# A change to a kernel

A Trainium2 kernel in raw Bass. Each change is traced through the code before it is run; then its result is given, and at the end why.

## The inputs

From the reference program:

~~~python
kernel_name = 'mk_conv_preact_d2_conv_nhwc768_c8d5a5'
~~~

The reference program's inputs, by name, type and shape:

~~~text
x: float32 [4, 32, 32, 768]
L0_conv_Wq: float32 [768, 768]
L0_conv_bq: float32 [768]
L0_conv_Wk: float32 [768, 768]
L0_conv_bk: float32 [768]
L0_conv_Wv: float32 [768, 768]
L0_conv_bv: float32 [768]
L0_conv_Wp: float32 [768, 768]
L0_conv_bp: float32 [768]
L0_conv_rel_h: float32 [63, 64]
L0_conv_rel_w: float32 [63, 64]
L1_conv_qkv_w: float32 [2304, 768]
L1_conv_out_w: float32 [768, 768]
~~~

## The kernel

This version passes the check below. Parts that the changes do not touch are left out, as marked.

~~~python
import concourse.bass as bass
from concourse import mybir
F32 = mybir.dt.float32
F32R = mybir.dt.float32r
ALU = mybir.AluOpType
ACT = mybir.ActivationFunctionType
AX = mybir.AxisListType
IMAGES, SIDE, CHANNELS, HEADS, LAYERS = 4, 32, 768, 12, 2
PHASES = IMAGES * LAYERS
TOKENS = SIDE * SIDE
HEAD_DIM = CHANNELS // HEADS
CT = CHANNELS // 128
PAIRS = HEADS // 2
QT = TOKENS // 128
HALF = TOKENS // 2
CHUNK = 256
QK_CHUNKS, V_CHUNKS, O_CHUNKS = 6, 3, 3
CHUNKS = QK_CHUNKS + V_CHUNKS + O_CHUNKS
TILES = 2 * CT
VN = V_CHUNKS * QT
GROUP = CHANNELS // 32
GROUP_SPAN = 3
EPS = 1e-5
# ... lines 24 to 26 left out
UNITS = (2 * QT, QT)
# ... lines 28 to 30 left out
SETS = 3
# ... lines 32 to 65 left out
def maxima_in_v(layer):
    return [V_MAX_FROM[layer] + int(V_MAX_EVERY[layer] * k) for k in range(UNITS[layer])]
def units_before(f, p):
    return sum(PAIRS * UNITS[g % 2] for g in range(f)) + p * UNITS[f % 2]
def unit_no(f, p, u):
    return units_before(f, p) + u + 1
def adds_before(f, p):
    return sum(PAIRS * ADDS[g % 2] for g in range(f)) + p * ADDS[f % 2]
def add_no(f, p, u):
    if f % 2:
        return adds_before(f, p) + u + 1
    return adds_before(f, p) + (u + 1 if u < 2 else u - 1)
EVERY_UNIT = [(f, p, u) for f in range(PHASES) for p in range(PAIRS) for u in range(UNITS[f % 2])]
def pair_no(f, p):
    return f * PAIRS + p + 1
# ... lines 81 to 86 stand in the diff
    def __init__(self, nc, at):
        self.nc, self.at = nc, at
    def put(self, name, shape, dtype=F32, at=None):
        size = 4
        for n in shape[1:]:
            size *= n
        where = self.at if at is None else at
        t = self.nc.alloc_sbuf_tensor_at(name, shape, dtype, offset=where)
        if at is None:
            self.at += (size + 31) // 32 * 32
        return t
def build(nc, x_in, w_in, bqk_in, bv_in, bp_in, rel_in, onehot_in, mask_in, group_src, ident_in,
          g_mem, x1_mem, y_out):
    blocks = group_blocks()
    m = Memory(nc, (nc.sbuf_base + 31) // 32 * 32)
    KB = 1024
    one = m.at
# ... lines 104 to 110 stand in the diff
    recip4 = m.put("recip4", [128, HALF], at=one + 46 * KB)
    two = m.at
    q_hi = m.put("q_hi", [128, CT, TOKENS], F32R)
    q_lo = m.put("q_lo", [128, CT, TOKENS], F32R)
    k_hi = m.put("k_hi", [128, CT, TOKENS], F32R)
    k_lo = m.put("k_lo", [128, CT, TOKENS], F32R)
    o_raw = m.put("o_raw", [128, CT, TOKENS], at=two + 48 * KB)
    recip = m.put("recip", [128, CT, TOKENS], at=two + 72 * KB)
    rel_raw = m.put("rel_raw", [128, 128], at=two)
    onehot_raw = m.put("onehot_raw", [128, TOKENS], at=two + 8 * KB)
    three = m.at
    v = m.put("v", [128, QT, CHANNELS])
    xr = m.put("xr", [128, CT, TOKENS], at=three)
    g = m.put("g", [128, G_SLOTS, 2, TOKENS], at=three)
    w_hi, w_lo, raw = [], [], []
    for s in range(2):
        w_hi.append(m.put(f"w_hi{s}", [128, CT, CHUNK], F32R))
        raw.append(m.put(f"raw{s}", [128, CT, CHUNK], at=m.at))
# ... lines 129 to 134 stand in the diff
        b_hi_raw.append(m.put(f"b_hi_raw{s}", [128, TOKENS], at=at))
        b_lo.append(m.put(f"b_lo{s}", [128, TOKENS], F32R, at=at + 4 * KB))
        b_lo_raw.append(m.put(f"b_lo_raw{s}", [128, TOKENS], at=at + 4 * KB))
    onehot = m.put("onehot", [128, TOKENS], F32R)
    ident = m.put("ident", [128, 128])
# ... lines 140 to 142 left out
    bqk = m.put("bqk", [128, TILES])
    bv = m.put("bv", [128, CT])
    bp = m.put("bp", [128, CT])
    bn = m.put("bn", [128, CT, 2, 6])
    mean_var = m.put("mean_var", [128, CT, 2])
    group_mv = m.put("group_mv", [128, CT, 2])
    shift2 = m.put("shift2", [128, 2, CT])
    variance = m.put("variance", [128, CT])
    power = m.put("power", [128, CT])
    rstd = m.put("rstd", [128, CT])
# ... lines 153 to 155 left out
    score = nc.alloc_psum_tensor("score", [128, 2, 2, HALF], F32)
    mx = nc.alloc_psum_tensor("mx", [128, 2, HALF], F32)
    head_out = nc.alloc_psum_tensor("head_out", [128, 2, HALF], F32)
# ... lines 159 to 165 left out
    xin_in, xr_in, x_spilled, y_sent = sems("xin_in", CT), sems("xr_in", CT), sem("x_spilled"), sem("y_sent")
    g_sent, bias_in, recip_in = sems("g_sent", G_SLOTS), sems("bias_in", SETS), sem("recip_in")
    bn_ok, mv_ok, gsum_ok, gmv_ok, shift_ok, shift2_ok = (sem(n) for n in (
        "bn_ok", "mv_ok", "gsum_ok", "gmv_ok", "shift_ok", "shift2_ok"))
    gshift_ok, var_ok, rstd_ok, normed = (sem(n) for n in ("gshift_ok", "var_ok", "rstd_ok", "normed"))
    a_hi_ok, a_lo_ok, w_hi_ok, w_lo_ok = (sem(n) for n in ("a_hi_ok", "a_lo_ok", "w_hi_ok", "w_lo_ok"))
    qk_mm, qk_hi_ok, qk_lo_ok = sem("qk_mm"), sem("qk_hi_ok"), sem("qk_lo_ok")
    g_mm, g_act, g_dve = sem("g_mm"), sem("g_act"), sem("g_dve")
    v_mm, v_ok, o_mm, o_ok = sem("v_mm"), sem("v_ok"), sem("o_mm"), sem("o_ok")
    turned, b_first, max_mm, max_ok, col_ok, shift_mm = (sem(n) for n in (
        "turned", "b_first", "max_mm", "max_ok", "col_ok", "shift_mm"))
    shifted, b_hi_ok, b_lo_ok = sem("shifted"), sem("b_hi_ok"), sem("b_lo_ok")
    score_ok, prob_ok, pv_done, added, acc_zero = (sem(n) for n in (
# ... lines 179 to 186 stand in the diff
            for dst, src in ((rel_raw, rel_in), (ident, ident_in), (onehot_raw, onehot_in),
                             (bqk, bqk_in), (bv, bv_in), (bp, bp_in)):
                sp.dma_start(dst[:], src).then_inc(const_in, 16)
            for i in range(CT):
                sp.dma_start(xin[:, i, :], x_in[0, :, i, :]).then_inc(xin_in[i], 16)
            sp.dma_start(group[:, :, :], group_src).then_inc(group_in, 16)
            def weights(f, c):
                if c == CHUNKS:
                    f, c = f + 1, 0
                if f == PHASES:
                    return
                if c >= 2:
                    if c - 2 < QK_CHUNKS:
                        sp.wait_ge(qk_mm, f * TILES + 2 * (c - 2) + 2)
                    elif c - 2 < QK_CHUNKS + V_CHUNKS:
                        sp.wait_ge(v_mm, f * VN + QT * (c - 2 - QK_CHUNKS + 1))
                    else:
                        sp.wait_ge(o_mm, f * TILES + 4 * (c - 2 - QK_CHUNKS - V_CHUNKS + 1))
                elif f:
                    sp.wait_ge(o_mm, f * TILES - 4 + 4 * c)
                sp.dma_start(raw[c % 2][:, :, :].rearrange("p a b -> p (a b)"), w_in[f % 2, c])\
                    .then_inc(raw_in[c % 2], 16)
            def send_g(f, p):
                n, s = f // 2 * 2 + p // G_SLOTS + 1, p % G_SLOTS
                sp.wait_ge(g_act, 2 * (f // 2 * PAIRS + p + 1))
                sp.wait_ge(g_dve, 2 * (f // 2 * PAIRS + p + 1))
                sp.dma_start(g_mem[p].rearrange("h r q -> r h q"), g[:, s, :, :]).then_inc(g_sent[s], 16)
                return n
            def load_bias(f, p):
                s = p % SETS
                if p >= SETS:
# ... lines 218 to 225 stand in the diff
                sp.wait_ge(g_sent[p % G_SLOTS], 16 * (f // 2 * 2 + p // G_SLOTS + 1))
                for h in range(2):
                    for part, dst in ((0, b_lo_raw[s]), (1, b_hi_raw[s])):
                        a = 64 * h + SIDE * part
                        band = bass.AP(g_mem[p].tensor, ((p * 2 + h) * 128 + 64 * part) * TOKENS,
                                       [[TOKENS, SIDE], [TOKENS + SIDE, SIDE], [1, SIDE]])
                        sp.dma_start(dst[a:a + SIDE, :].rearrange("p (i j) -> p i j", j=SIDE), band)\
                            .then_inc(bias_in[s], 16)
            def spread(f, p):
                sp.wait_ge(recip_ok, 2 * pair_no(f, p))
                for n in range(4):
                    for k in range(2):
                        a = 64 * (n // 2) + 32 * k
                        sp.dma_start(recip[a:a + 32, p, n % 2 * HALF:(n % 2 + 1) * HALF],
# ... lines 240 to 242 left out
            for f in range(PHASES):
                layer, image = f % 2, f // 2
# ... lines 245 to 269 left out
                last = PAIRS - 1
                sp.wait_ge(pv_done, unit_no(f, last, UNITS[layer] - 1))
                if layer == 1:
                    sp.wait_ge(x_spilled, 16 * CT * (image + 1))
# ... lines 274 to 278 left out
                sp.wait_ge(sum_mm, pair_no(f, last))
                if f + 1 < PHASES:
                    sp.dma_start(group[:, :, :], group_src).then_inc(group_in, 16)
                spread(f, last)
                if layer == 1 and f + 1 < PHASES:
                    for i in range(CT):
                        if i == CT - 1:
                            sp.wait_ge(recip_in, 128 * pair_no(f, last))
                        sp.dma_start(xin[:, i, :], x_in[image + 1, :, i, :]).then_inc(xin_in[i], 16)
# ... lines 288 to 291 left out
                for o in range(CT):
                    if o == 4:
                        weights(f, CHUNKS)
                    sp.wait_ge(o_ok, f * TILES + 2 * o + 2)
                    if layer == 0:
                        sp.dma_start(x1_mem[:, o, :], xr[:, o, :]).then_inc(x_spilled, 16)
                    else:
                        sp.dma_start(y_out[image, :, o, :], xr[:, o, :]).then_inc(y_sent, 16)
                if f + 1 < PHASES:
                    weights(f + 1, 1)
            sp.wait_ge(y_sent, 16 * CT * IMAGES)
# ... lines 303 to 310 stand in the diff
                for p in range(PAIRS):
                    for u in range(UNITS[layer]):
                        ug = units_before(f, p) + u
                        _, a, b = unit_at(layer, u)
                        now = prob[:, ug % P_SLOTS, :, 0:b - a]
                        before = adds_before(f, p)
                        if layer == 1:
                            if u == 0:
                                gp.wait_ge(sum_mm, pair_no(f, p) - 1)
                                if p == 0:
                                    gp.wait_ge(v_mm, (f + 1) * VN)
                                nc.gpsimd.memset(acc[:, :, :], 0.0).then_inc(acc_zero, 1)
                                gp.wait_ge(acc_zero, f // 2 * PAIRS + p + 1)
                            else:
                                gp.wait_ge(added, before + u)
                            gp.wait_ge(prob_ok, ug + 1)
                            nc.gpsimd.tensor_tensor(acc[:, :, a:b], acc[:, :, a:b], now,
                                                    ALU.add).then_inc(added, 1)
                        elif u >= 2:
                            gp.wait_ge(prob_ok, ug + 1)
                            if u < 4:
                                if u == 2 and pair_no(f, p) > 1:
                                    gp.wait_ge(sum_mm, pair_no(f, p) - 1)
                                with_ = prob[:, (ug - 2) % P_SLOTS, :, :]
                            else:
                                gp.wait_ge(added, before + u - 3)
                                with_ = acc[:, :, a:b]
                            nc.gpsimd.tensor_tensor(acc[:, :, a:b], with_, now, ALU.add).then_inc(added, 1)
# ... lines 339 to 341 left out
        def _(act):
            def weight_hi(f, c):
                n = f * CHUNKS + c
                act.wait_ge(raw_in[c % 2], 16 * (n // 2 + 1))
                nc.scalar.activation(w_hi[c % 2][:, :, :], raw[c % 2][:, :, :], ACT.Copy).then_inc(w_hi_ok, 1)
            def input_hi(f, i):
                act.wait_ge(normed, f * CT + i + 1)
                nc.scalar.activation(a_hi[:, i, :], xin[:, i, :], ACT.Copy).then_inc(a_hi_ok, 1)
# ... lines 350 to 364 left out
            def bias_hi(f, p):
                act.wait_ge(shifted, pair_no(f, p))
                s = p % SETS
                nc.scalar.activation(b_hi[s][:, :], b_lo_raw[s][:, :], ACT.Copy).then_inc(b_hi_ok, 1)
            def out_copy(f, p):
                act.wait_ge(pv_done, unit_no(f, p, UNITS[f % 2] - 1))
                nc.scalar.activation(o_raw[:, p, :], head_all, ACT.Copy).then_inc(out_copied, 1)
            def sums_copy(f, p):
                act.wait_ge(sum_mm, pair_no(f, p))
                if pair_no(f, p) > 1:
                    act.wait_ge(recip_ok, 2 * (pair_no(f, p) - 1))
                nc.scalar.activation(sums4[:, :], mx[:, 0, :], ACT.Copy).then_inc(sums_out, 1)
            def out_hi(f, p):
                act.wait_ge(scaled, pair_no(f, p))
# ... lines 379 to 382 left out
                    nc.scalar.activation(q_hi[:, p, :], o_raw[:, p, :], ACT.Copy).then_inc(o_hi_ok, 1)
            weight_hi(0, 0)
            for i in range(CT):
                input_hi(0, i)
# ... lines 387 to 393 stand in the diff
                    act.wait_ge(qk_mm, f * TILES + j + 1)
                    dst = q_hi if j < CT else k_hi
                    src = score[:, j % 2, :, :].rearrange("p a b -> p (a b)")
                    if layer == 0:
                        nc.scalar.activation(dst[:, j % CT, :], src, ACT.Identity,
# ... lines 399 to 406 stand in the diff
                        if image and p == 0:
                            act.wait_ge(y_sent, 16 * CT * image)
                        nc.scalar.activation(g[0:64, p % G_SLOTS, 0, :], mx_all[0:64, :],
                                             ACT.Copy).then_inc(g_act, 1)
# ... lines 411 to 414 left out
                    if j % 2 == 1 and j < TILES - 1:
                        weight_hi(f, j // 2 + 2)
                if layer == 0:
                    for s in range(G_SLOTS):
                        act.wait_ge(g_sent[s], 32 * (image + 1))
                else:
                    act.wait_ge(x_spilled, 16 * CT * (image + 1))
# ... lines 422 to 436 left out
                for p in range(PAIRS):
                    for u in range(UNITS[layer]):
                        ug = units_before(f, p) + u
                        _, a, b = unit_at(layer, u)
                        act.wait_ge(score_ok, ug + 1)
# ... lines 442 to 461 left out
                        else:
# ... lines 463 to 466 left out
                            if u == 6 and p < 2:
                                weight_hi(f, QK_CHUNKS + V_CHUNKS + p)
# ... lines 469 to 474 left out
                out_hi(f, PAIRS - 1)
                weight_hi(f, CHUNKS - 1)
                if layer == 1 and f + 1 < PHASES:
                    for i in range(CT):
# ... lines 479 to 486 stand in the diff
                dve.wait_ge(w_hi_ok, f * CHUNKS + c + 1)
                s = c % 2
                nc.vector.tensor_tensor(w_lo[s][:, :, :], raw[s][:, :, :], w_hi[s][:, :, :].bitcast(F32),
                                        ALU.subtract).then_inc(w_lo_ok, 1)
            nc.vector.memset(ones[:, :], 1.0).then_inc(const_ok, 1)
            nc.vector.memset(power[:, :], -0.5).then_inc(const_ok, 1)
# ... lines 493 to 496 left out
            nc.vector.tensor_tensor(rel_lo[:, :], rel_raw[:, :], rel_hi[:, :].bitcast(F32),
                                    ALU.subtract).then_inc(const_ok, 1)
            def statistics(f, i):
                src = xr[:, i, :] if f % 2 else xin[:, i, :]
# ... lines 501 to 529 stand in the diff
            def input_lo(f, i):
                dve.wait_ge(a_hi_ok, f * CT + i + 1)
                nc.vector.tensor_tensor(a_lo[:, i, :], xin[:, i, :], a_hi[:, i, :].bitcast(F32),
                                        ALU.subtract).then_inc(a_lo_ok, 1)
            def maximum(f, p, k):
                layer = f % 2
                t, part, a, b = max_at(layer, k)
                dve.wait_ge(max_mm, unit_no(f, p, k))
                nc.vector.reduce_max(max_part[:, t, part, :], mx[:, :, 0:b - a], AX.X).then_inc(max_ok, 1)
                if k < UNITS[layer] - 1:
                    return
                dve.wait_ge(max_ok, unit_no(f, p, k))
# ... lines 542 to 546 left out
            def shift(f, p):
                s = p % SETS
                dve.wait_ge(shift_mm, pair_no(f, p))
# ... lines 550 to 560 left out
            def invert(f, p, part):
                if part == 0:
                    dve.wait_ge(sums_out, pair_no(f, p))
                    if pair_no(f, p) > 1:
                        dve.wait_ge(recip_in, 128 * (pair_no(f, p) - 1))
                cols = slice(part * CHUNK, (part + 1) * CHUNK)
                nc.vector.reciprocal(recip4[:, cols], sums4[:, cols]).then_inc(recip_ok, 1)
            def normalise(f, p):
                dve.wait_ge(recip_in, 128 * pair_no(f, p))
                dve.wait_ge(out_copied, pair_no(f, p))
                nc.vector.tensor_tensor(o_raw[:, p, :], o_raw[:, p, :], recip[:, p, :],
                                        ALU.mult).then_inc(scaled, 1)
            def out_lo(f, p):
                dve.wait_ge(o_hi_ok, pair_no(f, p))
                if f % 2 == 0:
                    nc.vector.scalar_tensor_tensor(q_lo[:, p, :], o_raw[:, p, :], bv[:, p:p + 1],
                                                   q_hi[:, p, :].bitcast(F32), ALU.add,
                                                   ALU.subtract).then_inc(o_lo_ok, 1)
                else:
                    nc.vector.tensor_tensor(q_lo[:, p, :], o_raw[:, p, :], q_hi[:, p, :].bitcast(F32),
                                            ALU.subtract).then_inc(o_lo_ok, 1)
# ... lines 582 to 603 stand in the diff
                for j in range(TILES):
                    dve.wait_ge(qk_hi_ok, f * TILES + j + 1)
                    dst, hi = (q_lo, q_hi) if j < CT else (k_lo, k_hi)
                    src = score[:, j % 2, :, :].rearrange("p a b -> p (a b)")
                    if layer == 0:
                        nc.vector.scalar_tensor_tensor(dst[:, j % CT, :], src, bqk[:, j:j + 1],
                                                       hi[:, j % CT, :].bitcast(F32), ALU.add,
                                                       ALU.subtract).then_inc(qk_lo_ok, 1)
# ... lines 612 to 619 stand in the diff
                        if image and p == 0:
                            dve.wait_ge(y_sent, 16 * CT * image)
                        nc.vector.tensor_copy(g[0:64, p % G_SLOTS, 1, :], head_all[0:64, :])\
                            .then_inc(g_dve, 1)
                        nc.vector.tensor_copy(
                            g[64:128, p % G_SLOTS, 1, :].rearrange("p (w h) -> p w h", h=SIDE),
                            head_all[64:128, :].rearrange("p (h w) -> p w h", w=SIDE)).then_inc(g_dve, 1)
                    if j % 2 == 1 and j < TILES - 1:
                        weight_lo(f, j // 2 + 2)
                weight_lo(f, QK_CHUNKS + 1)
                for k in range(UNITS[layer]):
                    maximum(f, 0, k)
                    if k == (3, 0)[layer]:
                        weight_lo(f, QK_CHUNKS + 2)
# ... lines 634 to 636 left out
                for p in range(PAIRS):
# ... lines 638 to 660 left out
                    if layer == 1 and p < 2:
                        weight_lo(f, QK_CHUNKS + V_CHUNKS + p)
                    if layer == 1 and p:
                        invert(f, p - 1, 1)
                last = PAIRS - 1
                if layer == 1:
                    normalise(f, last - 1)
                    out_lo(f, last - 1)
                invert(f, last, 0)
# ... lines 670 to 714 stand in the diff
            def split_product(out, w, a, first, last):
# ... lines 716 to 738 stand in the diff
                if n:
                    pe.wait_ge(g_act, 2 * n)
                    pe.wait_ge(g_dve, 2 * n)
                for half in range(2):
                    cols = slice(half * HALF, (half + 1) * HALF)
                    for k, (r, q) in enumerate(((rel_hi, q_hi), (rel_hi, q_lo), (rel_lo, q_hi))):
                        for h, out in enumerate((mx, head_out)):
                            last = nc.tensor.matmul(out[:, half, :], r[rows_of(h), :], q[rows_of(h), p, cols],
                                                    start=(k == 0), stop=(k == 2))
                last.then_inc(g_mm, 1)
            sums_issued, shifts_issued, maxima_issued = [0], [0], [0]
            def maximum(f, p, k):
                s = p % SETS
                t, _, a, b = max_at(f % 2, k)
                if k == 0:
                    pe.wait_ge(b_first, pair_no(f, p))
                    if shifts_issued[0]:
                        pe.wait_ge(shifted, shifts_issued[0])
                if sums_issued[0]:
                    pe.wait_ge(sums_out, sums_issued[0])
# ... lines 759 to 765 left out
                for h in range(2):
                    last = nc.tensor.matmul(mx[:, h, 0:b - a], b_hi[s][rows_of(h), queries],
                                            onehot[rows_of(h), a:b], start=False, stop=True)
                last.then_inc(max_mm, 1)
            def shift(f, p):
                pe.wait_ge(col_ok, pair_no(f, p))
                if sums_issued[0]:
                    pe.wait_ge(sums_out, sums_issued[0])
                for t in range(QT):
                    for h in range(2):
                        last = nc.tensor.matmul(mx_all[rows_of(h), t * 128:(t + 1) * 128],
                                                max_col[:, t, h:h + 1].to_broadcast([128, 64]), ident[:, :],
                                                start=True, stop=True)
                last.then_inc(shift_mm, 1)
                shifts_issued[0] += 1
            def scores(f, p, u):
# ... lines 782 to 793 left out
                if u == 0:
                    pe.wait_ge(shifted, pair_no(f, p))
                    if layer == 0:
                        pe.wait_ge(b_hi_ok, f // 2 * PAIRS + p + 1)
                for h in range(2):
                    last = nc.tensor.matmul(score[:, slot, h, 0:b - a], onehot[rows_of(h), keys],
                                            b_hi[s][rows_of(h), a:b], start=False, stop=(layer == 1))
                if layer == 0:
                    if u == 0:
                        pe.wait_ge(b_lo_ok, f // 2 * PAIRS + p + 1)
                    for h in range(2):
                        last = nc.tensor.matmul(score[:, slot, h, 0:b - a], onehot[rows_of(h), keys],
                                                b_lo[s][rows_of(h), a:b], start=False, stop=True)
                last.then_inc(score_ok, 1)
            def values(f, p, u):
# ... lines 809 to 812 left out
                if u == 0 and pair_no(f, p) > 1:
                    pe.wait_ge(out_copied, pair_no(f, p) - 1)
                if layer == 0:
                    first, final = t == 0, t == QT - 1
                else:
                    first, final = u < 2, u == QT - 1
                for half, x, y in halves(a, b):
                    for h in range(2):
                        last = nc.tensor.matmul(
                            head_out[rows_of(h), half, x - half * HALF:y - half * HALF],
                            v[:, t, p * 128 + 64 * h:p * 128 + 64 * h + 64],
                            prob[:, ug % P_SLOTS, h, x - a:y - a],
                            start=first, stop=final, skip_group_check=(layer == 1))
                last.then_inc(pv_done, 1)
            def sums(f, p):
                pe.wait_ge(added, adds_before(f, p) + ADDS[f % 2])
                if shifts_issued[0]:
                    pe.wait_ge(shifted, shifts_issued[0])
                if maxima_issued[0]:
                    pe.wait_ge(max_ok, maxima_issued[0])
                for n in range(4):
                    last = nc.tensor.matmul(mx[32 * n:32 * n + 32, 0, :], ones[:, :],
                                            acc[:, n // 2, n % 2 * HALF:(n % 2 + 1) * HALF],
# ... lines 836 to 865 stand in the diff
                    pe.wait_ge(w_lo_ok, f * CHUNKS + chunk + 1)
                    for t in range(QT):
                        n = c * QT + t
                        if n < 4:
                            pe.wait_ge(qk_lo_ok, f * TILES + TILES - 1 + n // 2)
                        else:
                            pe.wait_ge(v_ok, f * VN + n - 3)
                        tok = slice(t * 128, (t + 1) * 128)
                        for i in range(CT):
                            last = split_product(score[:, n // 2 % 2, n % 2, 0:CHUNK],
                                                 (a_hi[:, i, tok], a_lo[:, i, tok]),
                                                 (w_hi[s][:, i, :], w_lo[s][:, i, :]),
                                                 i == 0, i == CT - 1)
                            if i == CT - 1:
                                last.then_inc(v_mm, 1)
# ... lines 881 to 884 left out
                for p in range(PAIRS):
                    made = 0
                    for step in range(UNITS[layer] // 2):
# ... lines 888 to 902 left out
                        elif p:
                            values(f, p - 1, UNITS[layer] - 2)
                            values(f, p - 1, UNITS[layer] - 1)
                        if step == 1 and p:
                            sums(f, p - 1)
                        if p + 1 < PAIRS and step == shift_step(layer, p):
                            shift(f, p + 1)
# ... lines 910 to 943 stand in the diff
    from concourse.bass_utils import run_bass_kernel_spmd
    f32 = np.float32
    def tiles(a):
        a = np.asarray(a)
# ... lines 948 to 950 left out
    def chunks(w):
        w = tiles(w)
# ... lines 953 to 956 left out
    weights = np.stack([
        np.stack(sum((chunks(inputs[f"L0_conv_W{n}"]) for n in "qkvp"), [])),
# ... lines 959 to 972 left out
    group = np.stack([same[i * 128:(i + 1) * 128, j * 128:(j + 1) * 128] for i, j in group_blocks()], axis=1)
# ... lines 974 to 996 left out
~~~

## The check

Each version is built for the chip and then run in the instruction-level simulator with its race detector on. The run must end, and the outputs must be finite and agree with the reference within bounds. A version can fail by a data race, a semaphore race, a deadlock, NaN or inf, wrong values, a read of memory that it has not written, or a refusal by the build. The simulator fills memory that was never written with NaN and refuses most reads of bytes that still belong to an earlier tile. The race detector takes semaphore waits and drains, with what follows from them, as order. Queue order serves between TensorE's matmuls and transposes, except in the row-tile case below; on another engine it does not order a compute instruction's write after an earlier compute instruction's read, whatever the distance. It also counts as data races, when nothing orders them, two engines on one PSUM bank and 32-partition quadrant, reads included; two matmuls from different row tiles of one tiling mode into one bank and quadrant; and two Pool instructions in which different Q7 cores both read or both write the same 16 partitions, the cores being counted from each operand's start partition. A wait on an engine's compute instruction covers its earlier compute instructions. Most reads of SBUF or PSUM bytes last written under another tensor's name are refused, padding included.

## Change 1, to the kernel above

~~~diff
--- before.py
+++ after.py
@@ -81,6 +81,12 @@
 def bias_loaded(f, p):
     uses = PAIRS // SETS
     return sum(uses * (16 if g % 2 else 64) for g in range(f)) + (p // SETS + 1) * (16 if f % 2 else 64)
+def norm_parts(f):
+    return [range(0, 3), range(3, 6)] if f % 2 or f == 0 else [range(CT)]
+def norm_no(f, k):
+    return sum(len(norm_parts(e)) for e in range(f)) + k + 1
+def part_of(f, i):
+    return [i in tiles for tiles in norm_parts(f)].index(True)
 def rows_of(h):
     return slice(64 * h, 64 * h + 64)
 class Memory:
@@ -104,7 +110,6 @@
     a_hi = m.put("a_hi", [128, CT, TOKENS], F32R)
     a_lo = m.put("a_lo", [128, CT, TOKENS], F32R)
     xin = m.put("xin", [128, CT, TOKENS], at=one + 24 * KB)
-    group = m.put("group", [128, len(blocks), 128], at=one)
     prob = m.put("prob", [128, P_SLOTS, 2, HALF], at=one)
     acc = m.put("acc", [128, 2, TOKENS], at=one + 20 * KB)
     sums4 = m.put("sums4", [128, HALF], at=one + 44 * KB)
@@ -129,6 +134,7 @@
         w_lo.append(m.put(f"w_lo{s}", [128, CT, CHUNK], F32R))
     bias_at = [m.at, one + 28 * KB, one + 36 * KB]
     m.at += 8 * KB
+    group = m.put("group", [128, len(blocks), 128], at=bias_at[0] + 4 * KB)
     b_hi, b_lo, b_hi_raw, b_lo_raw = [], [], [], []
     for s, at in enumerate(bias_at):
         b_hi.append(m.put(f"b_hi{s}", [128, TOKENS], F32R, at=at))
@@ -179,8 +185,9 @@
         "score_ok", "prob_ok", "pv_done", "added", "acc_zero"))
     sum_mm, sums_out, recip_ok, out_copied = (sem(n) for n in ("sum_mm", "sums_out", "recip_ok", "out_copied"))
     scaled, o_hi_ok, o_lo_ok = sem("scaled"), sem("o_hi_ok"), sem("o_lo_ok")
+    def out_at(n):
+        return head_out[:, n % 2, :] if n % 6 > 3 else score[:, n % 6 // 2, n % 2, :]
     N_SETUP = 5
-    NORM_AT = 5
     with nc.Block() as block:
         @block.sync
         def _(sp):
@@ -218,8 +225,8 @@
                     sp.wait_ge(score_ok, unit_no(f, p - SETS, UNITS[f % 2] - 1))
                 elif s:
                     sp.wait_ge(v_mm, (f + 1) * VN)
-                elif f:
-                    sp.wait_ge(score_ok, unit_no(f - 1, SETS, UNITS[1 - f % 2] - 1))
+                else:
+                    sp.wait_ge(gshift_ok, norm_no(f, len(norm_parts(f)) - 1))
                 if f % 2:
                     sp.dma_start(b_lo_raw[s][:, :], mask_in).then_inc(bias_in[s], 16)
                     return
@@ -303,8 +310,11 @@
         @block.gpsimd
         def _(gp):
             def deviation(f):
-                gp.wait_ge(var_ok, f + 1)
-                nc.gpsimd.tensor_tensor(rstd[:, :], variance[:, :], power[:, :], ALU.pow).then_inc(rstd_ok, 1)
+                for k, tiles in enumerate(norm_parts(f)):
+                    t = slice(tiles[0], tiles[-1] + 1)
+                    gp.wait_ge(var_ok, norm_no(f, k))
+                    nc.gpsimd.tensor_tensor(rstd[:, t], variance[:, t], power[:, t],
+                                            ALU.pow).then_inc(rstd_ok, 1)
             deviation(0)
             for f in range(PHASES):
                 layer = f % 2
@@ -387,7 +397,7 @@
             for f in range(PHASES):
                 layer, image = f % 2, f // 2
                 if layer == 1:
-                    for i in range(CT):
+                    for i in range(3, CT):
                         input_hi(f, i)
                 weight_hi(f, 1)
                 for j in range(TILES):
@@ -399,8 +409,8 @@
                                              bias=bqk[:, j:j + 1]).then_inc(qk_hi_ok, 1)
                     else:
                         nc.scalar.activation(dst[:, j % CT, :], src, ACT.Copy).then_inc(qk_hi_ok, 1)
-                    if layer == 0 and 1 <= j <= PAIRS:
-                        p = j - 1
+                    if layer == 0 and 2 <= j < PAIRS + 2:
+                        p = j - 2
                         act.wait_ge(g_mm, image * PAIRS + p + 1)
                         if image + p // G_SLOTS:
                             act.wait_ge(g_sent[p % G_SLOTS], 16 * (image * 2 + p // G_SLOTS))
@@ -479,8 +489,11 @@
                         input_hi(f + 1, i)
                         if i == 3:
                             weight_hi(f + 1, 0)
-                elif f + 1 < PHASES:
+                elif layer == 0:
+                    input_hi(f + 1, 0)
+                    input_hi(f + 1, 1)
                     weight_hi(f + 1, 0)
+                    input_hi(f + 1, 2)
         @block.vector
         def _(dve):
             def weight_lo(f, c):
@@ -501,29 +514,34 @@
                 for half in range(2):
                     nc.vector.bn_stats(bn[:, i, half, :], src[:, half * HALF:(half + 1) * HALF])\
                         .then_inc(bn_ok, 1)
-            def aggregate(f):
-                dve.wait_ge(bn_ok, (f + 1) * 2 * CT)
-                for i in range(CT):
+            def aggregate(f, k):
+                tiles = norm_parts(f)[k]
+                dve.wait_ge(bn_ok, 2 * (f * CT + tiles[-1] + 1))
+                for i in tiles:
                     nc.vector.bn_aggr(mean_var[:, i, :], bn[:, i, :, :].rearrange("p a b -> p (a b)"))\
                         .then_inc(mv_ok, 1)
-            def group_means(f):
-                dve.wait_ge(gsum_ok, f + 1)
-                nc.vector.tensor_copy(group_mv[:, :, :],
-                                      mx[:, 0, 0:2 * CT].rearrange("p (i k) -> p i k", k=2))\
+            def group_means(f, k):
+                tiles = norm_parts(f)[k]
+                t = slice(tiles[0], tiles[-1] + 1)
+                dve.wait_ge(gsum_ok, norm_no(f, k))
+                nc.vector.tensor_copy(group_mv[:, t, :],
+                                      mx[:, 0, 2 * t.start:2 * t.stop].rearrange("p (i k) -> p i k", k=2))\
                     .then_inc(gmv_ok, 1)
-                dve.wait_ge(gmv_ok, f + 1)
-                dve.wait_ge(mv_ok, (f + 1) * CT)
-                nc.vector.tensor_tensor(shift2[:, 0, :], mean_var[:, :, 0], group_mv[:, :, 0],
+                dve.wait_ge(gmv_ok, norm_no(f, k))
+                dve.wait_ge(mv_ok, f * CT + t.stop)
+                nc.vector.tensor_tensor(shift2[:, 0, t], mean_var[:, t, 0], group_mv[:, t, 0],
                                         ALU.subtract).then_inc(shift_ok, 1)
-                dve.wait_ge(shift_ok, f + 1)
-                nc.vector.tensor_tensor(shift2[:, 1, :], shift2[:, 0, :], shift2[:, 0, :],
+                dve.wait_ge(shift_ok, norm_no(f, k))
+                nc.vector.tensor_tensor(shift2[:, 1, t], shift2[:, 0, t], shift2[:, 0, t],
                                         ALU.mult).then_inc(shift2_ok, 1)
-            def group_variances(f):
-                dve.wait_ge(gshift_ok, f + 1)
-                nc.vector.scalar_tensor_tensor(variance[:, :], mx[:, 1, 0:CT], EPS,
-                                               group_mv[:, :, 1], ALU.add, ALU.add).then_inc(var_ok, 1)
+            def group_variances(f, k):
+                tiles = norm_parts(f)[k]
+                t = slice(tiles[0], tiles[-1] + 1)
+                dve.wait_ge(gshift_ok, norm_no(f, k))
+                nc.vector.scalar_tensor_tensor(variance[:, t], mx[:, 1, t], EPS,
+                                               group_mv[:, t, 1], ALU.add, ALU.add).then_inc(var_ok, 1)
             def norm(f, i):
-                dve.wait_ge(rstd_ok, f + 1)
+                dve.wait_ge(rstd_ok, norm_no(f, part_of(f, i)))
                 src = xr[:, i, :] if f % 2 else xin[:, i, :]
                 nc.vector.tensor_scalar(xin[:, i, :], src, group_mv[:, i, 0:1],
                                         rstd[:, i:i + 1], ALU.subtract, ALU.mult).then_inc(normed, 1)
@@ -582,22 +600,33 @@
             for i in range(CT):
                 dve.wait_ge(xin_in[i], 16)
                 statistics(0, i)
-            aggregate(0)
-            group_means(0)
-            group_variances(0)
+                if i == 2:
+                    aggregate(0, 0)
+                    group_means(0, 0)
+                if i == 3:
+                    group_variances(0, 0)
             weight_lo(0, 0)
-            for i in range(CT):
+            norm(0, 0)
+            aggregate(0, 1)
+            norm(0, 1)
+            input_lo(0, 0)
+            norm(0, 2)
+            input_lo(0, 1)
+            group_means(0, 1)
+            input_lo(0, 2)
+            group_variances(0, 1)
+            for i in range(3, CT):
                 norm(0, i)
-                if i:
+                if i > 3:
                     input_lo(0, i - 1)
             input_lo(0, CT - 1)
             for f in range(PHASES):
                 layer, image = f % 2, f // 2
                 nx = f + 1
                 if layer == 1:
-                    for i in range(CT):
+                    for i in range(3, CT):
                         norm(f, i)
-                        if i:
+                        if i > 3:
                             input_lo(f, i - 1)
                     input_lo(f, CT - 1)
                 weight_lo(f, 1)
@@ -612,8 +641,8 @@
                     else:
                         nc.vector.tensor_tensor(dst[:, j % CT, :], src, hi[:, j % CT, :].bitcast(F32),
                                                 ALU.subtract).then_inc(qk_lo_ok, 1)
-                    if layer == 0 and 1 <= j <= PAIRS:
-                        p = j - 1
+                    if layer == 0 and 2 <= j < PAIRS + 2:
+                        p = j - 2
                         dve.wait_ge(g_mm, image * PAIRS + p + 1)
                         if image + p // G_SLOTS:
                             dve.wait_ge(g_sent[p % G_SLOTS], 16 * (image * 2 + p // G_SLOTS))
@@ -670,45 +699,62 @@
                 invert(f, last, 1)
                 normalise(f, last)
                 out_lo(f, last)
+                if layer == 1 and nx < PHASES:
+                    for i in range(CT):
+                        dve.wait_ge(xin_in[i], 16 * (image + 2))
+                        statistics(nx, i)
+                    aggregate(nx, 0)
                 for n in range(TILES):
                     o, half = n // 2, n % 2
                     dve.wait_ge(o_mm, f * TILES + n + 1)
                     if half == 0:
                         dve.wait_ge(xr_in[o], 16 * (f + 1))
                     dst = xr[:, o, half * HALF:(half + 1) * HALF]
-                    src = score[:, n // 2 % 2, n % 2, :]
                     if layer == 0:
-                        nc.vector.scalar_tensor_tensor(dst, src, bp[:, o:o + 1], dst, ALU.add,
+                        nc.vector.scalar_tensor_tensor(dst, out_at(n), bp[:, o:o + 1], dst, ALU.add,
                                                        ALU.add).then_inc(o_ok, 1)
                     else:
-                        nc.vector.tensor_tensor(dst, src, dst, ALU.add).then_inc(o_ok, 1)
+                        nc.vector.tensor_tensor(dst, out_at(n), dst, ALU.add).then_inc(o_ok, 1)
                     if n == 5:
                         weight_lo(f, CHUNKS - 1)
-                    if n == 10 and nx < PHASES:
-                        weight_lo(nx, 0)
-                    if layer == 0 and half == 1:
-                        dve.wait_ge(o_ok, f * TILES + n + 1)
-                        statistics(nx, o)
-                    if layer == 1 and nx < PHASES:
-                        if n in (2, 3, 4):
-                            for i in (2 * n - 4, 2 * n - 3):
-                                dve.wait_ge(xin_in[i], 16 * (image + 2))
-                                statistics(nx, i)
-                        if n == 4:
-                            aggregate(nx)
-                        if n == NORM_AT:
-                            group_means(nx)
-                            group_variances(nx)
-                        if n > NORM_AT:
-                            norm(nx, n - NORM_AT - 1)
-                            if n > NORM_AT + 1:
-                                input_lo(nx, n - NORM_AT - 2)
-                        if n == TILES - 1:
-                            input_lo(nx, CT - 1)
-                if layer == 0:
-                    aggregate(nx)
-                    group_means(nx)
-                    group_variances(nx)
+                    if layer == 0:
+                        if half == 1:
+                            dve.wait_ge(o_ok, f * TILES + n + 1)
+                            statistics(nx, o)
+                        if n == 5:
+                            aggregate(nx, 0)
+                        if n == 7:
+                            group_means(nx, 0)
+                        if n == 8:
+                            group_variances(nx, 0)
+                            norm(nx, 0)
+                        if n == 9:
+                            norm(nx, 1)
+                            input_lo(nx, 0)
+                        if n == 10:
+                            norm(nx, 2)
+                            input_lo(nx, 1)
+                            weight_lo(nx, 0)
+                        if n == 11:
+                            aggregate(nx, 1)
+                            input_lo(nx, 2)
+                            group_means(nx, 1)
+                            group_variances(nx, 1)
+                    elif nx < PHASES:
+                        if n == 6:
+                            group_means(nx, 0)
+                        if n == 7:
+                            group_variances(nx, 0)
+                        if n >= 7:
+                            norm(nx, n - 7)
+                        if n >= 8:
+                            input_lo(nx, n - 8)
+                        if n == 10:
+                            weight_lo(nx, 0)
+                        if n == 11:
+                            norm(nx, 5)
+                            input_lo(nx, 4)
+                            input_lo(nx, 5)
         @block.tensor
         def _(pe):
             pe.wait_ge(const_ok, N_SETUP)
@@ -716,23 +762,29 @@
                 nc.tensor.matmul(out, w[0], a[0], start=first, stop=False)
                 nc.tensor.matmul(out, w[0], a[1], start=False, stop=False)
                 return nc.tensor.matmul(out, w[1], a[0], start=False, stop=last)
-            def averages(bank, stats, width, done):
-                spans = CT // GROUP_SPAN
-                out = mx[:, bank, 0:CT * width].rearrange("p (a j k) -> p a j k", a=spans, k=width)
+            def averages(f, k, bank, stats, width, done):
+                tiles = norm_parts(f)[k]
+                a, b = tiles[0], tiles[-1] + 1
+                out = mx[:, bank, a * width:b * width].rearrange(
+                    "p (a j k) -> p a j k", j=GROUP_SPAN, k=width)
+                src = stats[:, a:b, :].rearrange("p (a i) k -> p a i k", i=GROUP_SPAN)
                 for j in range(GROUP_SPAN):
-                    from_tiles = [(n, i) for n, (i, k) in enumerate(blocks) if k == j]
-                    for k, (n, i) in enumerate(from_tiles):
-                        last = nc.tensor.matmul(out[:, :, j, :], group[:, n, :], stats(i),
-                                                start=(k == 0), stop=(k == len(from_tiles) - 1))
+                    from_tiles = [(n, i) for n, (i, e) in enumerate(blocks) if e == j]
+                    for e, (n, i) in enumerate(from_tiles):
+                        last = nc.tensor.matmul(out[:, :, j, :], group[:, n, :], src[:, :, i, :],
+                                                start=(e == 0), stop=(e == len(from_tiles) - 1))
                 last.then_inc(done, 1)
-            def group_averages(f):
+            def mean_averages(f, k):
                 pe.wait_ge(group_in, 16 * (f + 1))
-                pe.wait_ge(mv_ok, (f + 1) * CT)
-                averages(0, lambda i: mean_var[:, :, :].rearrange(
-                    "p (a i) k -> p a i k", i=GROUP_SPAN)[:, :, i, :], 2, gsum_ok)
-                pe.wait_ge(shift2_ok, f + 1)
-                averages(1, lambda i: shift2[:, 1, :].rearrange(
-                    "p (a i) -> p a i", i=GROUP_SPAN)[:, :, i:i + 1], 1, gshift_ok)
+                pe.wait_ge(mv_ok, f * CT + norm_parts(f)[k][-1] + 1)
+                if f:
+                    pe.wait_ge(sums_out, f * PAIRS)
+                averages(f, k, 0, mean_var, 2, gsum_ok)
+            def shift_averages(f, k):
+                pe.wait_ge(shift2_ok, norm_no(f, k))
+                if k:
+                    pe.wait_ge(var_ok, norm_no(f, k - 1))
+                averages(f, k, 1, shift2[:, 1, :].unsqueeze(2), 1, gshift_ok)
             def relative(f, p):
                 pe.wait_ge(qk_lo_ok, f * TILES + p + 1)
                 n = f // 2 * PAIRS + p
@@ -836,30 +888,45 @@
                                             start=True, stop=True)
                 last.then_inc(sum_mm, 1)
                 sums_issued[0] += 1
-            group_averages(0)
+            mean_averages(0, 0)
+            shift_averages(0, 0)
             for f in range(PHASES):
                 layer = f % 2
-                for j in range(TILES):
-                    c, s = j // 2, j // 2 % 2
-                    cols = slice(j % 2 * 128, j % 2 * 128 + 128)
+                def project(j, i):
+                    s, cols = j // 2 % 2, slice(j % 2 * 128, j % 2 * 128 + 128)
+                    if j == 0:
+                        pe.wait_ge(a_lo_ok, f * CT + i + 1)
+                    for half in range(2):
+                        tokens = slice(half * HALF, (half + 1) * HALF)
+                        last = split_product(score[:, j % 2, half, :],
+                                             (w_hi[s][:, i, cols], w_lo[s][:, i, cols]),
+                                             (a_hi[:, i, tokens], a_lo[:, i, tokens]),
+                                             i == 0, i == CT - 1)
+                    if i == CT - 1:
+                        last.then_inc(qk_mm, 1)
+                pe.wait_ge(w_lo_ok, f * CHUNKS + 1)
+                for j in range(2):
+                    if f:
+                        pe.wait_ge(o_ok, (f - 1) * TILES + 8 + 2 * j)
+                    for i in range(3):
+                        project(j, i)
+                        if len(norm_parts(f)) > 1 and j == 0 and i == 1:
+                            mean_averages(f, 1)
+                        if len(norm_parts(f)) > 1 and j == 0 and i == 2:
+                            shift_averages(f, 1)
+                for i in range(3, CT):
+                    for j in range(2):
+                        project(j, i)
+                for j in range(2, TILES):
                     if j % 2 == 0:
-                        pe.wait_ge(w_lo_ok, f * CHUNKS + c + 1)
-                    if j >= 2:
-                        pe.wait_ge(qk_lo_ok, f * TILES + j - 1)
-                    elif f:
+                        pe.wait_ge(w_lo_ok, f * CHUNKS + j // 2 + 1)
+                    if j == 2 and f:
                         pe.wait_ge(o_ok, f * TILES)
+                    pe.wait_ge(qk_lo_ok, f * TILES + j - 1)
                     for i in range(CT):
-                        if j == 0:
-                            pe.wait_ge(a_lo_ok, f * CT + i + 1)
-                        for half in range(2):
-                            tokens = slice(half * HALF, (half + 1) * HALF)
-                            last = split_product(score[:, j % 2, half, :],
-                                                 (w_hi[s][:, i, cols], w_lo[s][:, i, cols]),
-                                                 (a_hi[:, i, tokens], a_lo[:, i, tokens]),
-                                                 i == 0, i == CT - 1)
-                    last.then_inc(qk_mm, 1)
-                    if layer == 0 and 1 <= j <= PAIRS:
-                        relative(f, j - 1)
+                        project(j, i)
+                    if layer == 0 and j < PAIRS + 2:
+                        relative(f, j - 2)
                 early = maxima_in_v(layer)
                 for c in range(V_CHUNKS):
                     chunk, s = QK_CHUNKS + c, c % 2
@@ -910,34 +977,41 @@
                 last_pair = PAIRS - 1
                 values(f, last_pair, UNITS[layer] - 2)
                 values(f, last_pair, UNITS[layer] - 1)
-                def output(n, c, chunk):
-                    o, half, s = n // 2, n % 2, chunk % 2
+                def output(n, c):
+                    o, half, s = n // 2, n % 2, (QK_CHUNKS + V_CHUNKS + n // 4) % 2
                     cols, h = slice(o % 2 * 128, o % 2 * 128 + 128), slice(half * HALF, (half + 1) * HALF)
-                    last = split_product(score[:, n // 2 % 2, n % 2, :],
-                                         (w_hi[s][:, c, cols], w_lo[s][:, c, cols]),
+                    last = split_product(out_at(n), (w_hi[s][:, c, cols], w_lo[s][:, c, cols]),
                                          (q_hi[:, c, h], q_lo[:, c, h]), c == 0, c == CT - 1)
                     if c == CT - 1:
                         last.then_inc(o_mm, 1)
-                chunk = QK_CHUNKS + V_CHUNKS
-                pe.wait_ge(w_lo_ok, f * CHUNKS + chunk + 1)
+                first = f * CHUNKS + QK_CHUNKS + V_CHUNKS
+                pe.wait_ge(w_lo_ok, first + 1)
                 pe.wait_ge(prob_ok, unit_no(f, last_pair, UNITS[layer] - 1))
-                for c in range(CT):
+                for c in range(2):
                     pe.wait_ge(o_lo_ok, f * PAIRS + c + 1)
                     for n in range(4):
-                        output(n, c, chunk)
-                    if c == 0:
-                        sums(f, last_pair)
-                for n in range(4, TILES):
-                    chunk = QK_CHUNKS + V_CHUNKS + n // 4
-                    if n % 4 == 0:
-                        pe.wait_ge(w_lo_ok, f * CHUNKS + chunk + 1)
-                    pe.wait_ge(o_ok, f * TILES + n - 3)
+                        output(n, c)
+                sums(f, last_pair)
+                pe.wait_ge(w_lo_ok, first + 2)
+                pe.wait_ge(out_copied, pair_no(f, last_pair))
+                for c in range(2):
+                    for n in range(4, 6):
+                        output(n, c)
+                for c in range(2, CT):
+                    pe.wait_ge(o_lo_ok, f * PAIRS + c + 1)
+                    for n in range(6):
+                        output(n, c)
+                for n in range(6, TILES):
+                    if n == 8:
+                        pe.wait_ge(w_lo_ok, first + 3)
+                    pe.wait_ge(o_ok, f * TILES + n - 5)
                     for c in range(CT):
-                        output(n, c, chunk)
-                    if layer == 1 and n == NORM_AT and f + 1 < PHASES:
-                        group_averages(f + 1)
-                if layer == 0:
-                    group_averages(f + 1)
+                        output(n, c)
+                    if f + 1 < PHASES:
+                        if n == 6 + (layer == 0):
+                            mean_averages(f + 1, 0)
+                        if n == 7 + (layer == 0):
+                            shift_averages(f + 1, 0)
 def kernel(**inputs):
     import numpy as np
     import concourse.bacc as bacc
~~~

### Trace

**Step 1. Hunks in order.**
- New `norm_parts`, `norm_no`, `part_of`: phases 0 and odd have two parts, later even phases one.
- `group` moves from `one` to `bias_at[0] + 4 * KB`, over `b_lo0`/`b_lo_raw0`.
- `out_at(n)`: outputs rotate over six banks, `head_out` included. `NORM_AT` goes.
- `load_bias` slot 0 waits `gshift_ok`.
- `deviation` runs per part on `variance`, `rstd`.
- ACT: layer 1 starts at `input_hi` 3; g copies move to j = 2..7; `input_hi` 0..2 move into the layer 0 tail.
- DVE: statistics, means, variances and norms per part; prologue and tail reordered.
- PE: `averages` split into mean and shift; `project` interleaves j = 0,1; `relative` moves to j = 2..7; output order changes.

**Step 2. Counts.** The parts are 2,2,1,2,1,2,1,2. `norm_no(0,0)`=1, (0,1)=2, (1,0)=3, (1,1)=4, (2,0)=5, (3,0)=6. `gsum_ok`, `gmv_ok`, `shift_ok`, `shift2_ok`, `gshift_ok`, `var_ok`, `rstd_ok` each rise once per part. `mv_ok` stays per tile: part 0 of phase 1 wants 6+3=9. Each has one incrementing engine.

**Step 3. Does `group` fit, and who shares its bytes?** With groups of 24 channels and spans of three tiles, neighbouring tiles share groups: blocks 00,01,10,11,12,21,22, seven of 512 B, 3584 B in the 4096 B half slot. The reload follows `sp.wait_ge(sum_mm, pair_no(f, last))`. PE's last `b_lo0` read is pair 3, and PE waited `b_hi_ok`, `b_lo_ok` and `shifted`, so the ACT and DVE uses come earlier too. The whole of `group` is rewritten under its own name before `pe.wait_ge(group_in, 16 * (f + 1))`.

**Step 4. Does the new slot 0 wait lose the old one?** The removed wait covered pair 3 of the previous phase. `gshift_ok` of the last part follows `group_in`, which follows the last `sum_mm`, hence those scores. It also covers the last `group` read. For phase 1 it needs 4, raised during `project`, whose chunk 0 was requested in the previous phase; sp owes nothing later to it. The sp order at 245 to 269 is left out. In layer 0, `send_g(p)` now depends on projection p+2, whose chunk is one that a sender following data readiness has already requested.

**Step 5. Part 1 averages against DVE reads of `mx`.** Mean part 1 writes bank 0, which `group_means(f,0)` reads. PE waits `mv_ok` of tile 5; `aggregate(f,1)` stands after `group_means(f,0)` on DVE, and a wait covers earlier instructions. Bank 1: `pe.wait_ge(var_ok, norm_no(f, k - 1))` covers `group_variances(f,0)`. Bank 0 before part 0: `sums_out >= f*PAIRS` covers ACT's read of the last sums. Bank 1 before part 0: `sums` had waited `shifted` and `max_ok`. Afterwards `relative(f,0)` waits `qk_lo_ok`, later on DVE than every variance read.

**Step 6. Shapes.** Part 1 means: `mx[:,0,6:12]` gives a=1, j=3, k=2; source `mean_var[:,3:6,:]` matches. Shift: columns 3:6, k=1, from `shift2[:,1,:].unsqueeze(2)`, [128,6,1]. Each j group finishes before the next start flag, so clearing the bank's bits, as the Trainium skill's PSUM page describes, spoils no open sum. DVE variance has a single PSUM input.

**Step 7. Outputs.** n=0..3 use the four score banks, 4,5 `head_out` 0,1, 6,7 score[0], 8,9 score[1], 10,11 `head_out`. The wait `n - 5` for n=6 is 1, meaning n=0 was read; n=10 needs 5, meaning n=4 was read; n=11 needs 6. n=4,5 wait `out_copied` of the last pair. Open groups hold six distinct banks, `sums` a seventh. Next phase j=0 waits 8 (n=6,7 read), j=1 waits 10 (n=8,9 read), and j=2 waits all twelve before `relative` or `values` touches `head_out`.

**Step 8. Weight slots.** Chunk 9 is slot 1, 10 slot 0, 11 slot 1. At c=5 the increments come in order n=0..5, so `o_mm` 4 means chunk 9 is finished. Next chunk 0 waits 8, next chunk 1 waits 12. Chunk 10's load needs only `v_mm`; its layer 0 conversion lines are left out, but layer 1 shows it in pair 1, before the PE wait for `first + 2`.

**Step 9. Layer 0 tail, is there a cycle?** DVE n=5 aggregates tiles 0..2; PE means follow n=7 outputs, which need `o_ok` 2. DVE `group_means` at n=7 receives `gsum_ok`. PE n=8 needs 3 and chunk 11, split at DVE n=5; then shift, then DVE variance at n=8. Norms 0..2 follow. ACT order input 0, input 1, weight 0, input 2 meets DVE order norm 0,1,2, input_lo 1, weight_lo, input_lo 2. sp requests chunk 0 after `o_ok` 8, with DVE already past n=7. At n=11 DVE waits for mean part 1; PE reaches it after project (0,1), needing `a_lo` 2, already given, and `mv_ok` from `aggregate(nx,1)`. Project (0,2) needs `input_lo` 2, which precedes `group_means(nx,1)`. No cycle.

**Step 10. Prologue and layer 1 tail.** Phase 0: `input_lo` 0,1 precede `group_means(0,1)`, `input_lo` 2 follows; PE asks a_lo 1, 2, mean, a_lo 3, shift. The order agrees. Layer 1: all statistics wait `xin_in`; the final load needs only the final `recip_in`, already met by `normalise`. PE mean after n=6, shift after n=7. Norm 3 and `input_lo` 2 at n=10 precede `weight_lo`, and ACT does weight 0 after input 3. n=11 finishes norms 4,5 and the three low parts.

**Step 11. Does the early norm overwrite live bytes?** xin tile 0 is 24..28 KiB, over half of `acc`; tiles 1,2 cover bias slot 1. DVE has waited `o_mm` for n=8, after `sums` on PE, which waited `added`. `a_hi` tiles 0..2 lie over `prob`; ACT's `normed` wait inherits the same order, including Pool's reads.

**Step 12. Small buffers.** `bn` reuse: `group_means` waited `mv_ok`. `mean_var`: `gsum_ok` and `shift_ok`. `shift2`: `gshift_ok`. `group_mv`: `a_hi_ok` follows `normed`. `rstd`: Pool's `var_ok` wait covers DVE's old norm reads. Part columns are disjoint, so norm 0..2 beside the part 1 work shares no bytes.

**Step 13. Shifted g copies.** `relative(f,p)` at j=p+2 waits copies made at j=p+1, whose projection is already issued. `q_hi`/`q_lo` tile p has `qk_lo_ok` p+1. Both copy engines use the same p.

**Step 14. Forecast.** No fault was found. The riskiest access is part 1 averages rewriting `mx` beside DVE reads, closed by `mv_ok` of the later aggregate and by the `var_ok` wait. The remaining doubt is sp's unseen order of sends, bias loads and weights. A pass is expected.

Verdict before the run: it passes the check (chance of passing: 83 in 100).

### Result

The version passed the check. It also gave the right result on a Trainium2 chip.

## Why change 1 passed

A near version deadlocked:

~~~text
DeadlockException: Deadlock detected!
simulate(): machine quiescent with 33 timeline(s) still parked — deadlock:
  core 0 I-1203: parked on SemWait { wait: SyncWait { sync_type: semaphore, id: 133, ant_name: Some("var_ok"), wait_mode: sem_ge_imm, wait_value: Some(2), wait_reg: None }, receive_overhead_ns: 35 }
  core 0 I-122: parked on SemWait { wait: SyncWait { sync_type: semaphore, id: 140, ant_name: Some("qk_mm"), wait_mode: sem_ge_imm, wait_value: Some(2), wait_reg: None }, receive_overhead_ns: 0 }
[cut]
~~~

From that version to this one:

~~~diff
--- before.py
+++ after.py
@@ -611,9 +611,9 @@
             norm(0, 1)
             input_lo(0, 0)
-            group_means(0, 1)
             norm(0, 2)
             input_lo(0, 1)
+            group_means(0, 1)
+            input_lo(0, 2)
             group_variances(0, 1)
-            input_lo(0, 2)
             for i in range(3, CT):
                 norm(0, i)
~~~

The place that could most easily break is the phase 0 prologue, where DVE and PE alternate. Between `project(0, 1)` and `project(0, 2)` PE issues `mean_averages(f, 1)`. `project` waits `pe.wait_ge(a_lo_ok, f * CT + i + 1)`, so tile 1 needs `a_lo_ok` 2, from `input_lo(0, 1)`. `group_means(0, 1)` waits `gsum_ok` 2, which those averages raise. It may stand only after `input_lo(0, 1)`, as printed. Likewise `group_variances(0, 1)` waits `gshift_ok` 2, raised after `project(0, 2)` has waited `a_lo_ok` 3, so `input_lo(0, 2)` must come first.

The near version put `group_means(0, 1)` before `input_lo(0, 1)`: DVE waits for PE, and PE for DVE's later instruction. It also put `group_variances(0, 1)` before `input_lo(0, 2)`, a second cycle that the first hides; alone it was not run.

The printed parked waits are consequences: `var_ok` 2 is Pool's `deviation(0)` for part 1, and `qk_mm` 2 fits sp's load of chunk 2. The DVE and PE waits are likely in the cut part. The deciding rule comes from the code: each engine meets its waits in program order, so every increment a wait needs must be reachable without passing that wait.

The trace in hindsight. The forecast was right. Step 10 decided it: it puts `input_lo` 0 and 1 before `group_means(0,1)` and `input_lo` 2 after it, and matches that to PE's order of `a_lo_ok` 1, 2, mean, 3, shift. Those are the lines in which the near version differs. Step 9 does the same for the layer 0 tail. The recounts hold: `norm_no` 1 to 6, seven blocks in 3584 B, `o_ok` 1, 5 and 6 for n = 6, 10 and 11.

Step 14 ranks the `mx` rewrite as riskiest, while the near run points at the order in step 10. Steps 4 and 8 lean on left-out lines, as does the doubt about sp's order; the pass and the correct chip result settle that doubt for this version.

To carry over. When a statistics exchange between two engines is split and interleaved with tile work, write both engines' waits and increments side by side for each phase, the prologue included, and check that no wait stands before an increment its partner needs first.
